# A change to a kernel

A Trainium2 kernel in Tile for eight cores. Each change is traced through the code before it is run; then its result is given, and at the end why.

## The inputs

From the reference program:

~~~python
kernel_name = 'mk_sandwich_d1_jaxref_r4_f5bb2b'
~~~

The reference program's inputs, by name, type and shape, before any split over the cores:

~~~text
L0_attn_x: bfloat16 [8, 512, 256]
L0_attn_Wqk_t: bfloat16 [256, 256]
L0_attn_Wv_t: bfloat16 [256, 256]
L0_attn_Wo_t: bfloat16 [256, 256]
L0_attn_tau_t: bfloat16 [16, 1, 1]
L0_attn_Wqk_c: bfloat16 [256, 256]
L0_attn_Wv_c: bfloat16 [256, 256]
L0_attn_Wo_c: bfloat16 [256, 256]
L0_attn_tau_c: bfloat16 [8, 1, 1]
L0_attn_ln1_w: bfloat16 [256]
L0_attn_ln1_b: bfloat16 [256]
L0_attn_ln2_w: bfloat16 [256]
L0_attn_ln2_b: bfloat16 [256]
L0_attn_gamma1: bfloat16 [256]
L0_attn_gamma2: bfloat16 [256]
L0_ffn_w_router: bfloat16 [256, 8]
L0_ffn_w1: bfloat16 [8, 256, 1024]
L0_ffn_b1: bfloat16 [8, 1024]
L0_ffn_w2: bfloat16 [8, 1024, 256]
L0_ffn_b2: bfloat16 [8, 256]
~~~

## The kernel

This version passes the check below.

~~~python
import concourse.bass as bass
from concourse import mybir
BF = mybir.dt.bfloat16
F = mybir.dt.float32
U32 = mybir.dt.uint32
I16 = mybir.dt.int16
I32 = mybir.dt.int32
ET = mybir.EngineType
A = mybir.AluOpType
AF = mybir.ActivationFunctionType
X = mybir.AxisListType.X
EPS = 1e-5
NSB = 8
WHY = "counts of this core's 512 tokens, bounded by construction"
def input_shard_spec():
    return {"L0_attn_x": (("core_a", "core_b", "hbm"), None, None)}
def kernel(tc, ins, outs):
    nc = tc.nc
    with tc.tile_pool(name="cp", bufs=1) as cp, tc.tile_pool(name="sp", bufs=2) as sp:
        ap_cm = tc.tile_pool(name="ap", bufs=2)
        wp = ap_cm.__enter__()
        pp_cm = tc.tile_pool(name="pp", bufs=1, space=bass.MemoryType.PSUM)
        pp = pp_cm.__enter__()
        n_ps = [0]
        def big(dt=F):
            n_ps[0] += 1
            return pp.tile([128, 1024 if dt == F else 2048], dt, name=f"big{n_ps[0]}", tag="big", bufs=3)
        def sm(dt=F):
            n_ps[0] += 1
            return pp.tile([128, 512 if dt == F else 1024], dt, name=f"sm{n_ps[0]}", tag="sm", bufs=2)
        nc.scalar.preload_act_table_set("natural_log_exp_and_others")
        x = cp.tile([128, 4, 256], BF, name="x")
        nc.sync.dma_start(out=x[:], in_=ins["L0_attn_x"][0].rearrange("(t p) d -> p t d", p=128))
        rows = cp.tile([88, 128], BF, name="rows")
        tau_b = cp.tile([128, 16], BF, name="tau_b")
        nc.sync.dma_start(out=tau_b[:], in_=ins["L0_attn_tau_t"].rearrange("h a b -> (a b h)").partition_broadcast(128))
        for i, n in enumerate(["L0_attn_ln1_w", "L0_attn_ln1_b", "L0_attn_ln2_w", "L0_attn_ln2_b"]):
            nc.sync.dma_start(out=rows[64 + 2 * i : 66 + 2 * i, :], in_=ins[n].rearrange("(k p) -> k p", p=128))
        nc.sync.dma_start(out=rows[0:64, :], in_=ins["L0_ffn_b1"].rearrange("e (m p) -> (e m) p", p=128))
        nc.sync.dma_start(out=rows[72:88, :], in_=ins["L0_ffn_b2"].rearrange("e (k p) -> (e k) p", p=128))
        def loadw(name, dst):
            nc.sync.dma_start(out=dst, in_=ins[name].rearrange("(k p) e -> p k e", p=128))
        wt = wp.tile([128, 2, 512], BF, name="wt", bufs=1)
        loadw("L0_attn_Wqk_t", wt[:, :, 0:256])
        loadw("L0_attn_Wv_t", wt[:, :, 256:512])
        wo_t = wp.tile([128, 2, 264], BF, name="wo_t", bufs=1)
        loadw("L0_attn_Wo_t", wo_t[:, :, 0:256])
        gam = wp.tile([128, 2, 256], BF, name="gam", bufs=1)
        nc.sync.dma_start(out=gam[:, 0, :], in_=ins["L0_attn_gamma1"][:].partition_broadcast(128))
        nc.sync.dma_start(out=gam[:, 1, :], in_=ins["L0_attn_gamma2"][:].partition_broadcast(128))
        wqk_c = wp.tile([128, 2, 256], BF, name="wqk_c", bufs=1)
        loadw("L0_attn_Wqk_c", wqk_c[:])
        wv_c = wp.tile([128, 2, 256], BF, name="wv_c", bufs=1)
        loadw("L0_attn_Wv_c", wv_c[:])
        wo_c = wp.tile([128, 2, 264], BF, name="wo_c", bufs=1)
        loadw("L0_attn_Wo_c", wo_c[:, :, 0:256])
        tauc_b = cp.tile([128, 8], BF, name="tauc_b")
        nc.sync.dma_start(out=tauc_b[:], in_=ins["L0_attn_tau_c"].rearrange("h a b -> (a b h)").partition_broadcast(128))
        wr = cp.tile([128, 2, 8], BF, name="wr")
        loadw("L0_ffn_w_router", wr[:])
        w1 = cp.tile([128, 8, 2, 1024], BF, name="w1")
        w2 = cp.tile([128, 8, 8, 256], BF, name="w2")
        for e in range(8):
            nc.sync.dma_start(out=w1[:, e, :, :], in_=ins["L0_ffn_w1"][e].rearrange("(k p) h -> p k h", p=128))
            nc.sync.dma_start(out=w2[:, e, :, :], in_=ins["L0_ffn_w2"][e].rearrange("(k p) h -> p k h", p=128))
        ident = cp.tile([128, 128], BF, name="ident")
        nc.gpsimd.memset(ident[:], 1.0)
        nc.gpsimd.affine_select(out=ident[:], in_=ident[:], compare_op=A.is_equal, fill=0.0, base=0,
                                pattern=[[-1, 128]], channel_multiplier=1)
        epst = cp.tile([128, 1], F, name="epst")
        nc.gpsimd.memset(epst[:], EPS)
        qA = wp.tile([128, 4, 16, 32], BF, name="qA", bufs=1)
        qB = wp.tile([128, 4, 16, 32], BF, name="qB", bufs=1)
        nc.gpsimd.memset(qA[:, :, :, 16:32], 0.0)
        nc.gpsimd.memset(qA[:, :, :, 19:22], 1.0)
        nc.gpsimd.memset(qB[:, :, :, 16:32], 0.0)
        nc.gpsimd.memset(qB[:, :, :, 16:19], 1.0)
        V = wp.tile([128, 4, 16, 17], BF, name="V", bufs=1)
        nc.gpsimd.memset(V[:, :, :, 16:17], 1.0)
        onesF = wp.tile([128, 128], F, name="onesF", bufs=1)
        nc.gpsimd.memset(onesF[:], 1.0)
        cmask = wp.tile([128, 128], F, name="cmask", bufs=1)
        nc.gpsimd.memset(cmask[:], -1e30)
        for hh in range(4):
            nc.gpsimd.memset(cmask[32 * hh : 32 * hh + 32, 32 * hh : 32 * hh + 32], 0.0)
        iota8 = cp.tile([128, 4, 8], F, name="iota8")
        for e in range(8):
            nc.gpsimd.memset(iota8[:, :, e : e + 1], float(e))
        utri = cp.tile([128, 128], BF, name="utri")
        nc.gpsimd.memset(utri[:], 1.0)
        nc.gpsimd.affine_select(out=utri[:], in_=utri[:], compare_op=A.is_gt, fill=0.0, base=0,
                                pattern=[[1, 128]], channel_multiplier=-1)
        onesB = cp.tile([128, 128], BF, name="onesB")
        nc.gpsimd.memset(onesB[:], 1.0)
        iota1 = cp.tile([128, 512], I16, name="iota1")
        nc.gpsimd.iota(iota1[:], pattern=[[1, 512]], base=0, channel_multiplier=0)
        xg = cp.tile([128, 2, 2, 1024], BF, name="xg")
        yeb = [cp.tile([128, 2, 1024], BF, name=f"ye{i}") for i in range(2)]
        def stats(src, name):
            mv = cp.tile([128, 4, 2], F, name="mv" + name)
            for t in range(4):
                st = sp.tile([128, 6], F, name="st", tag="st", bufs=4)
                nc.vector.bn_stats(out=st[:], in_=src(t))
                nc.vector.bn_aggr(out=mv[:, t, :], in_=st[:])
            return mv
        def rstd(var, name):
            r = cp.tile([128, 4, 1], F, name="r" + name)
            nc.scalar.activation(r[:], var, AF.Ln, bias=epst[:])
            nc.scalar.activation(r[:], r[:], AF.Exp, scale=-0.5)
            return r
        mv0 = stats(lambda t: x[:, t, :], "0")
        r0 = rstd(mv0[:, :, 1:2], "0")
        var1 = cp.tile([128, 4, 1], F, name="var1")
        nc.vector.tensor_tensor(out=var1[:], in0=mv0[:, :, 1:2], in1=r0[:], op=A.mult)
        nc.vector.tensor_tensor(out=var1[:], in0=var1[:], in1=r0[:], op=A.mult)
        r1 = rstd(var1[:], "1")
        nc.vector.tensor_tensor(out=r1[:], in0=r1[:], in1=r0[:], op=A.mult)
        st16 = cp.tile([128, 16], F, name="st16")
        nc.vector.tensor_scalar(out=st16[:], in0=tau_b[:], scalar1=-0.25, scalar2=1e-30, op0=A.mult, op1=A.max)
        nc.vector.scalar_tensor_tensor(out=st16[:], in0=tau_b[:], scalar=0.25, in1=st16[:], op0=A.mult, op1=A.max)
        nc.scalar.activation(st16[:], st16[:], AF.Ln)
        nc.scalar.activation(st16[:], st16[:], AF.Exp, scale=0.5)
        for k in range(2):
            wv_ = wt[:, k, 0:256].rearrange("p (h d) -> p h d", d=16)
            nc.vector.tensor_tensor(out=wv_, in0=wv_, in1=st16[:].unsqueeze(2).to_broadcast([128, 16, 16]), op=A.mult)
        for k in range(2):
            nc.gpsimd.tensor_tensor(out=wo_t[:, k, 0:256], in0=wo_t[:, k, 0:256], in1=gam[:, 0, :], op=A.mult)
            nc.gpsimd.tensor_tensor(out=wo_c[:, k, 0:256], in0=wo_c[:, k, 0:256], in1=gam[:, 1, :], op=A.mult)
        vec = cp.tile([128, 88], F, name="vec")
        vps = sm(BF)
        nc.tensor.transpose(vps[:, 0:88], rows[:], ident[0:88, 0:88])
        nc.vector.tensor_copy(out=vec[:], in_=vps[:, 0:88])
        xh = wp.tile([128, 4, 256], BF, name="xh", bufs=1)
        for t in range(4):
            nc.vector.tensor_scalar(out=xh[:, t, :], in0=x[:, t, :], scalar1=mv0[:, t, 0:1], scalar2=r1[:, t, :],
                                    op0=A.subtract, op1=A.mult)
        def ln_transpose(src, iw, ib, name):
            lnT = wp.tile([128, 2, 512], BF, name=name, bufs=1)
            for k in range(2):
                ps = sm(BF)
                for t in range(4):
                    nc.tensor.transpose(ps[:, t * 128 : t * 128 + 128], src[:, t, k * 128 : k * 128 + 128], ident[:])
                if iw is None:
                    nc.vector.tensor_copy(out=lnT[:, k, :], in_=ps[:, 0:512])
                else:
                    nc.vector.tensor_scalar(out=lnT[:, k, :], in0=ps[:, 0:512], scalar1=vec[:, iw + k : iw + k + 1],
                                            scalar2=vec[:, ib + k : ib + k + 1], op0=A.mult, op1=A.add)
            return lnT
        lnT = ln_transpose(xh, 64, 66, "lnT")
        q2 = cp.tile([128, 4, 16], F, name="q2")
        for t in range(4):
            ps = sm()
            for k in range(2):
                nc.tensor.matmul(ps[:], lhsT=lnT[:, k, t * 128 : t * 128 + 128], rhs=wt[:, k, :], start=k == 0, stop=k == 1)
            qs = ps[:, 0:256].rearrange("p (h d) -> p h d", d=16)
            nc.scalar.copy(out=qA[:, t, :, 0:16], in_=qs)
            nc.scalar.copy(out=qB[:, t, :, 0:16], in_=qs)
            nc.vector.tensor_copy(out=V[:, t, :, 0:16], in_=ps[:, 256:512].rearrange("p (h d) -> p h d", d=16))
            sq = wp.tile([128, 16, 16], F, name="sq", tag="sq")
            nc.vector.tensor_tensor(out=sq[:], in0=qA[:, t, :, 0:16], in1=qA[:, t, :, 0:16], op=A.mult)
            nc.vector.reduce_sum(out=q2[:, t, :], in_=sq[:], axis=X)
        rem = cp.tile([128, 4, 16], F, name="rem")
        nc.vector.tensor_scalar(out=q2[:], in0=q2[:], scalar1=-0.5, scalar2=None, op0=A.mult)
        nc.vector.tensor_copy(out=qA[:, :, :, 16:17].rearrange("p t h o -> p t (h o)"), in_=q2[:])
        nc.vector.tensor_tensor(out=rem[:], in0=q2[:], in1=qA[:, :, :, 16:17].rearrange("p t h o -> p t (h o)"), op=A.subtract)
        nc.vector.tensor_copy(out=qA[:, :, :, 17:18].rearrange("p t h o -> p t (h o)"), in_=rem[:])
        nc.vector.tensor_tensor(out=rem[:], in0=rem[:], in1=qA[:, :, :, 17:18].rearrange("p t h o -> p t (h o)"), op=A.subtract)
        nc.vector.tensor_copy(out=qA[:, :, :, 18:19].rearrange("p t h o -> p t (h o)"), in_=rem[:])
        nc.vector.tensor_copy(out=qB[:, :, :, 19:22].rearrange("p t h o -> p (t h) o"),
                              in_=qA[:, :, :, 16:19].rearrange("p t h o -> p (t h) o"))
        aT = wp.tile([128, 4, 512], BF, name="aT", bufs=1)
        bT = wp.tile([128, 4, 512], BF, name="bT", bufs=1)
        for gp in range(2):
            for src, dst in ((qA, aT), (qB, bT)):
                ps = sm(BF)
                for gi in range(2):
                    for t in range(4):
                        nc.tensor.transpose(
                            ps[:, gi * 512 + t * 128 : gi * 512 + t * 128 + 128],
                            src[:, t, (2 * gp + gi) * 4 : (2 * gp + gi) * 4 + 4, :].rearrange("p h d -> p (h d)"), ident[:])
                nc.vector.tensor_copy(out=dst[:, 2 * gp : 2 * gp + 2, :].rearrange("p g n -> p (g n)"), in_=ps[:])
        y0h = wp.tile([128, 4, 256], BF, name="y0h", bufs=1)
        y0l = wp.tile([128, 4, 256], BF, name="y0l", bufs=1)
        Xc = cp.tile([128, 4, 8], F, name="Xc")
        XR = cp.tile([128, 4, 8], F, name="XR")
        csb = cp.tile([128, 8], F, name="csb")
        tauc = cp.tile([128, 2], F, name="tauc")
        def side():
            y0 = wp.tile([128, 4, 256], F, name="y0", bufs=1)
            for t in range(4):
                nc.vector.tensor_scalar(out=y0[:, t, :], in0=x[:, t, :], scalar1=mv0[:, t, 0:1], scalar2=r0[:, t, :],
                                        op0=A.subtract, op1=A.mult)
                nc.gpsimd.tensor_copy(out=y0h[:, t, :], in_=y0[:, t, :])
                nc.gpsimd.tensor_tensor(out=y0l[:, t, :], in0=y0[:, t, :], in1=y0h[:, t, :], op=A.subtract)
            nc.gpsimd.memset(xg[:, :, :, 512:1024], 0.0)
            for i in range(2):
                nc.gpsimd.memset(yeb[i][:], 0.0)
            for hh in range(4):
                nc.vector.tensor_scalar(out=tauc[32 * hh : 32 * hh + 32, :], in0=tauc_b[32 * hh : 32 * hh + 32, hh:8:4],
                                        scalar1=2.0 * 512.0 ** -0.5, scalar2=None, op0=A.mult)
            xT = ln_transpose(x, None, None, "xT")
            ps = sm()
            for t in range(4):
                for k in range(2):
                    nc.tensor.matmul(ps[:, t * 8 : t * 8 + 8], lhsT=xT[:, k, t * 128 : t * 128 + 128], rhs=wr[:, k, :],
                                     start=k == 0, stop=k == 1)
            for k in range(2):
                nc.tensor.matmul(ps[:, 32:40], lhsT=onesB[:], rhs=wr[:, k, :], start=k == 0, stop=k == 1)
            nc.vector.tensor_copy(out=csb[:], in_=ps[:, 32:40])
            for t in range(4):
                nc.vector.tensor_scalar(out=XR[:, t, :], in0=csb[:], scalar1=mv0[:, t, 0:1], scalar2=None, op0=A.mult)
            nc.vector.tensor_tensor(out=Xc[:].rearrange("p t e -> p (t e)"), in0=ps[:, 0:32],
                                    in1=XR[:].rearrange("p t e -> p (t e)"), op=A.subtract)
            nc.vector.tensor_tensor(out=XR[:], in0=Xc[:], in1=r0[:].to_broadcast([128, 4, 8]), op=A.mult)
            for w in (wo_t, wo_c):
                wT = wp.tile([128, 2, 256], BF, name="wT", tag="wT")
                ps = sm(BF)
                for k in range(2):
                    for j in range(2):
                        nc.tensor.transpose(ps[:, j * 256 + k * 128 : j * 256 + k * 128 + 128], w[:, k, j * 128 : j * 128 + 128], ident[:])
                nc.vector.tensor_copy(out=wT[:].rearrange("p j d -> p (j d)"), in_=ps[:, 0:512])
                ps = sm()
                for k in range(2):
                    for j in range(2):
                        nc.tensor.matmul(ps[:, k * 8 : k * 8 + 8], lhsT=wT[:, j, k * 128 : k * 128 + 128], rhs=wr[:, j, :],
                                         start=j == 0, stop=j == 1)
                nc.vector.tensor_copy(out=w[:, :, 256:264], in_=ps[:, 0:16].rearrange("p (k e) -> p k e", e=8))
        att = wp.tile([128, 4, 256], BF, name="att", bufs=1)
        for g in range(4):
            if g == 1:
                side()
            av = sm()
            avv = av[:, 0:272].rearrange("p (t h d) -> p t h d", t=4, h=4)
            for hp in range(2):
                Es = []
                for jb in range(4):
                    ps = big()
                    for i in range(2):
                        o = 32 * (2 * hp + i)
                        nc.tensor.matmul(ps[:, i * 512 : i * 512 + 512], lhsT=aT[o : o + 32, g, jb * 128 : jb * 128 + 128],
                                         rhs=bT[o : o + 32, g, :], start=True, stop=True)
                    E = wp.tile([128, 2, 512], BF, name="E", tag="E", bufs=10)
                    nc.scalar.activation(E[:].rearrange("p a n -> p (a n)"), ps[:], AF.Exp, scale=2.0)
                    Es.append(E)
                for i in range(2):
                    for ib in range(4):
                        for jb in range(4):
                            nc.tensor.matmul(avv[:, ib, 2 * hp + i, :], lhsT=Es[jb][:, i, ib * 128 : ib * 128 + 128],
                                             rhs=V[:, jb, 4 * g + 2 * hp + i, :], start=jb == 0, stop=jb == 3)
            rc = wp.tile([128, 4, 4, 1], F, name="rc", tag="rc")
            nc.vector.reciprocal(out=rc[:], in_=avv[:, :, :, 16:17])
            nc.vector.tensor_tensor(out=att[:, :, g * 64 : g * 64 + 64].rearrange("p t (h d) -> p t h d", h=4),
                                    in0=avv[:, :, :, 0:16], in1=rc[:].to_broadcast([128, 4, 4, 16]), op=A.mult)
        Yb = [big(), big()]
        def Yv(t, n=256):
            return Yb[t // 2][:, (t % 2) * 512 : (t % 2) * 512 + n]
        attT = wp.tile([128, 2, 512], BF, name="attT", bufs=1)
        for k in range(2):
            ps = sm(BF)
            for t in range(4):
                nc.tensor.transpose(ps[:, t * 128 : t * 128 + 128], att[:, t, k * 128 : k * 128 + 128], ident[:])
            nc.vector.tensor_copy(out=attT[:, k, 0:256], in_=ps[:, 0:256])
            nc.scalar.copy(out=attT[:, k, 256:512], in_=ps[:, 256:512])
        def lnstats(src, name, h, mv, r, nmr):
            for t in (2 * h, 2 * h + 1):
                st = sp.tile([128, 6], F, name="st", tag="st", bufs=4)
                nc.vector.bn_stats(out=st[:], in_=src(t))
                nc.vector.bn_aggr(out=mv[:, t, :], in_=st[:])
            hs = slice(2 * h, 2 * h + 2)
            nc.scalar.activation(r[:, hs, :], mv[:, hs, 1:2], AF.Ln, bias=epst[:])
            nc.scalar.activation(r[:, hs, :], r[:, hs, :], AF.Exp, scale=-0.5)
            nc.vector.scalar_tensor_tensor(out=nmr[:, hs, :], in0=mv[:, hs, 0:1], scalar=-1.0, in1=r[:, hs, :], op0=A.mult, op1=A.mult)
        def lntiles(name):
            return (cp.tile([128, 4, 2], F, name="mv" + name), cp.tile([128, 4, 1], F, name="r" + name),
                    cp.tile([128, 4, 1], F, name="nm" + name))
        def normalise(t, out, src, mv, r, nmr):
            if t % 2 == 0:
                nc.vector.tensor_scalar(out=out, in0=src, scalar1=mv[:, t, 0:1], scalar2=r[:, t, :], op0=A.subtract, op1=A.mult)
            else:
                nc.scalar.activation(out, src, AF.Identity, scale=r[:, t, :], bias=nmr[:, t, :])
        ln2 = lntiles("2")
        lcT = wp.tile([128, 2, 512], BF, name="lcT", bufs=1)
        qc = wp.tile([128, 4, 256], BF, name="qc", bufs=1)
        gb = big()
        for h in range(2):
            for t in (2 * h, 2 * h + 1):
                ts = slice(t * 128, t * 128 + 128)
                nc.tensor.matmul(Yv(t), lhsT=ident[:], rhs=y0h[:, t, :], start=True, stop=False, skip_group_check=True)
                nc.tensor.matmul(Yv(t), lhsT=ident[:], rhs=y0l[:, t, :], start=False, stop=False, skip_group_check=True)
                for k in range(2):
                    nc.tensor.matmul(Yv(t, 264), lhsT=attT[:, k, ts], rhs=wo_t[:, k, :], start=False, stop=k == 1, skip_group_check=True)
            lnstats(Yv, "2", h, *ln2)
        for h in range(2):
            for t in (2 * h, 2 * h + 1):
                normalise(t, xh[:, t, :], Yv(t), *ln2)
            ps = sm(BF)
            for k in range(2):
                for t in (2 * h, 2 * h + 1):
                    o = k * 256 + (t - 2 * h) * 128
                    nc.tensor.transpose(ps[:, o : o + 128], xh[:, t, k * 128 : k * 128 + 128], ident[:])
            nc.vector.tensor_scalar(out=lcT[:, 0, h * 256 : h * 256 + 256], in0=ps[:, 0:256], scalar1=vec[:, 68:69],
                                    scalar2=vec[:, 70:71], op0=A.mult, op1=A.add)
            nc.scalar.activation(lcT[:, 1, h * 256 : h * 256 + 256], ps[:, 256:512], AF.Identity, scale=vec[:, 69:70], bias=vec[:, 71:72])
            qps = sm()
            for i in range(2):
                t = 2 * h + i
                for k in range(2):
                    nc.tensor.matmul(qps[:, i * 256 : i * 256 + 256], lhsT=lcT[:, k, t * 128 : t * 128 + 128], rhs=wqk_c[:, k, :],
                                     start=k == 0, stop=k == 1)
            nc.vector.tensor_copy(out=qc[:, 2 * h, :], in_=qps[:, 0:256])
            nc.scalar.copy(out=qc[:, 2 * h + 1, :], in_=qps[:, 256:512])
        gps = gb[:, 0:256]
        for t in range(4):
            for m in range(2):
                ms = slice(m * 128, m * 128 + 128)
                nc.tensor.matmul(gps[:, ms], lhsT=qc[:, t, ms], rhs=qc[:, t, ms], start=t == 0 and m == 0, stop=t == 3, skip_group_check=True)
        GI = wp.tile([128, 2, 128], F, name="GI", bufs=1)
        nc.vector.scalar_tensor_tensor(out=GI[:], in0=gps.rearrange("p (m c) -> p m c", m=2), scalar=-0.5,
                                       in1=ident[:].unsqueeze(1).to_broadcast([128, 2, 128]), op0=A.mult, op1=A.mult)
        nc.tensor.matmul(gps, lhsT=onesF[:], rhs=GI[:].rearrange("p m c -> p (m c)"), start=False, stop=True, skip_group_check=True)
        vT = wp.tile([128, 2, 512], BF, name="vT", bufs=1)
        for m in range(2):
            ps = sm() if m == 0 else gb[:, 512:1024]
            for k in range(2):
                nc.tensor.matmul(ps[:], lhsT=wv_c[:, k, m * 128 : m * 128 + 128], rhs=lcT[:, k, :], start=k == 0, stop=k == 1)
            nc.scalar.copy(out=vT[:, m, :], in_=ps[:])
        L = wp.tile([128, 2, 128], F, name="L", bufs=1)
        for m in range(2):
            nc.vector.scalar_tensor_tensor(out=L[:, m, :], in0=gps[:, m * 128 : m * 128 + 128], scalar=tauc[:, m : m + 1], in1=cmask[:],
                                           op0=A.mult, op1=A.add)
        nmx = cp.tile([128, 2], F, name="nmx")
        nc.vector.tensor_reduce(out=nmx[:], in_=L[:], axis=X, op=A.max, negate=True)
        Pc = wp.tile([128, 2, 128], BF, name="Pc", bufs=1)
        den = cp.tile([128, 2], F, name="den")
        PW = wp.tile([128, 2, 264], BF, name="PW", bufs=1)
        for m in range(2):
            nc.scalar.activation(Pc[:, m, :], L[:, m, :], AF.Exp, bias=nmx[:, m : m + 1], accum_out=den[:, m : m + 1])
            nc.vector.reciprocal(out=den[:, m : m + 1], in_=den[:, m : m + 1])
            nc.vector.tensor_scalar(out=Pc[:, m, :], in0=Pc[:, m, :], scalar1=den[:, m : m + 1], scalar2=None, op0=A.mult)
            ps = sm()
            nc.tensor.matmul(ps[:, 0:264], lhsT=Pc[:, m, :], rhs=wo_c[:, m, :], start=True, stop=True)
            if m == 0:
                nc.vector.tensor_copy(out=PW[:, m, :], in_=ps[:, 0:264])
            else:
                nc.scalar.copy(out=PW[:, m, :], in_=ps[:, 0:264])
        ln3, ln4 = lntiles("3"), lntiles("4")
        mv3, r3, nm3 = ln3
        mv4, r4, nm4 = ln4
        lgs = wp.tile([128, 4, 8], F, name="lgs", bufs=1)
        mc = wp.tile([128, 4, 8], F, name="mc", bufs=1)
        mx = cp.tile([128, 4, 8], F, name="mx")
        mi = cp.tile([128, 4, 8], U32, name="mi")
        x1 = cp.tile([128, 4, 256], F, name="x1")
        zh = cp.tile([128, 4, 256], BF, name="zh")
        for h in range(2):
            for t in (2 * h, 2 * h + 1):
                for m in range(2):
                    nc.tensor.matmul(Yv(t, 264), lhsT=vT[:, m, t * 128 : t * 128 + 128], rhs=PW[:, m, :], start=False, stop=m == 1,
                                     skip_group_check=True)
            lnstats(Yv, "3", h, *ln3)
        for h in range(2):
            hs = slice(2 * h, 2 * h + 2)
            ext = Yb[h][:].rearrange("p (t n) -> p t n", t=2)[:, :, 256:264]
            nc.vector.tensor_tensor(out=mc[:, hs, :], in0=mv3[:, hs, 0:1].to_broadcast([128, 2, 8]),
                                    in1=csb[:].unsqueeze(1).to_broadcast([128, 2, 8]), op=A.mult)
            nc.vector.tensor_tensor(out=mc[:, hs, :], in0=XR[:, hs, :], in1=mc[:, hs, :], op=A.subtract)
            nc.vector.tensor_tensor(out=mc[:, hs, :], in0=ext, in1=mc[:, hs, :], op=A.add)
            nc.vector.tensor_tensor(out=mc[:, hs, :], in0=mc[:, hs, :], in1=r3[:, hs, :].to_broadcast([128, 2, 8]), op=A.mult)
            nc.vector.tensor_tensor(out=lgs[:, hs, :], in0=mc[:, hs, :], in1=Xc[:, hs, :], op=A.add)
            for t in (2 * h, 2 * h + 1):
                nc.vector.max_with_indices(out_max=mx[:, t, :], out_indices=mi[:, t, :], in_=lgs[:, t, :])
        ss = cp.tile([128, 4, 2, 2, 8], BF, name="ss")
        sf = cp.tile([128, 4, 2, 8], F, name="sf")
        mif = cp.tile([128, 4, 2], F, name="mif")
        nc.vector.tensor_copy(out=mif[:], in_=mi[:, :, 0:2])
        ib = mif[:].unsqueeze(3).to_broadcast([128, 4, 2, 8])
        iota8b = iota8[:].unsqueeze(2).to_broadcast([128, 4, 2, 8])
        nc.vector.tensor_tensor(out=ss[:, :, 0, :, :], in0=iota8b, in1=ib, op=A.is_equal)
        nc.vector.tensor_tensor(out=ss[:, :, 1, :, :], in0=iota8b, in1=ib, op=A.is_gt)
        for t in range(4):
            nc.vector.scalar_tensor_tensor(out=x1[:, t, :], in0=Yv(t), scalar=r3[:, t, :], in1=x[:, t, :], op0=A.mult, op1=A.add)
        for h in range(2):
            lnstats(lambda t: x1[:, t, :], "4", h, *ln4)
            for t in (2 * h, 2 * h + 1):
                normalise(t, zh[:, t, :], x1[:, t, :], *ln4)
        pr = cp.tile([128, 4, 8], F, name="pr")
        ps_ = cp.tile([128, 4, 1], F, name="ps_")
        gw = cp.tile([128, 4, 2], F, name="gw")
        nc.vector.tensor_tensor(out=pr[:], in0=mx[:], in1=mx[:, :, 0:1].to_broadcast([128, 4, 8]), op=A.subtract)
        nc.vector.tensor_tensor(out=pr[:], in0=pr[:], in1=r4[:].to_broadcast([128, 4, 8]), op=A.mult)
        nc.scalar.activation(pr[:], pr[:], AF.Exp)
        nc.vector.reduce_sum(out=ps_[:], in_=pr[:], axis=X)
        nc.vector.reciprocal(out=ps_[:], in_=ps_[:])
        nc.vector.tensor_tensor(out=gw[:], in0=pr[:, :, 0:2], in1=ps_[:].to_broadcast([128, 4, 2]), op=A.mult)
        nc.scalar.preload_act_table_set("gelu_apprx_tanh_and_others")
        pp_cm.__exit__(None, None, None)
        ap_cm.__exit__(None, None, None)
        ap_cm = tc.tile_pool(name="fw", bufs=2, reuse_waits="tile")
        wp = ap_cm.__enter__()
        pp_cm = tc.tile_pool(name="fp", bufs=1, space=bass.MemoryType.PSUM, reuse_waits="tile")
        fp = pp_cm.__enter__()
        def ft(tag, bufs, dt=F):
            n_ps[0] += 1
            return fp.tile([128, 512 if dt == F else 1024], dt, name=f"f{n_ps[0]}", tag=tag, bufs=bufs)
        pos = ft("t", 2)
        for i in range(4):
            nc.tensor.matmul(pos[:, 64:96], lhsT=onesB[:], rhs=ss[:, i].rearrange("p a j e -> p (a j e)"), start=i == 0,
                             stop=i == 3, skip_group_check=True)
        cnti = cp.tile([1, 32], I32, name="cnti")
        cntf = cp.tile([1, 32], F, name="cntf")
        nc.vector.tensor_copy(out=cntf[:], in_=pos[0:1, 64:96])
        nc.vector.tensor_tensor(out=cnti[:, 8:16], in0=cntf[:, 0:8], in1=cntf[:, 8:16], op=A.add)
        nc.vector.tensor_scalar(out=cnti[:, 8:16], in0=cnti[:, 8:16], scalar1=1.0, scalar2=None, op0=A.max)
        nc.vector.tensor_copy(out=cnti[:, 0:8], in_=cntf[:, 0:8])
        nc.vector.tensor_copy(out=cnti[:, 16:32], in_=cntf[:, 16:32])
        pos2 = ft("y", 2)
        pv = pos2[:, 0:64].rearrange("p (t a) -> p t a", t=4)
        sq = ss[:].rearrange("p t a j e -> p t a (j e)")
        nc.tensor.matmul(pv, lhsT=utri[:], rhs=sq[:, :, 0, :], start=True, stop=False, skip_group_check=True)
        for i in range(1, 4):
            nc.tensor.matmul(pv[:, i:4, :], lhsT=onesB[:], rhs=sq[:, 0 : 4 - i, 0, :], start=False, stop=False, skip_group_check=True)
        for i in range(4):
            nc.tensor.matmul(pv, lhsT=onesB[:], rhs=sq[:, i, 1, :].unsqueeze(1).to_broadcast([128, 4, 16]), start=False, stop=i == 3,
                             skip_group_check=True)
        nc.vector.tensor_tensor(out=sf[:].rearrange("p t j e -> p t (j e)"), in0=pv, in1=sq[:, :, 0, :], op=A.mult)
        gg = cp.tile([128, 4, 2], F, name="gg")
        nc.vector.reduce_sum(out=gg[:], in_=sf[:], axis=X)
        P = wp.tile([128, 2, 4, 512], BF, name="P", bufs=1)
        Pw = wp.tile([128, 2, 4, 512], BF, name="Pw", bufs=1)
        for j in range(2):
            for t in range(4):
                nc.vector.tensor_scalar(out=P[:, j, t, :], in0=iota1[:], scalar1=gg[:, t, j : j + 1], scalar2=None, op0=A.is_equal)
            for k in range(2):
                ps = ft("h", 4)
                for t in range(4):
                    nc.tensor.matmul(ps[:], lhsT=zh[:, t, k * 128 : k * 128 + 128], rhs=P[:, j, t, :], start=t == 0, stop=t == 3)
                if k == 0:
                    nc.vector.tensor_copy(out=xg[:, k, j, 0:512], in_=ps[:])
                else:
                    nc.scalar.copy(out=xg[:, k, j, 0:512], in_=ps[:])
        def regs(lo, engines, mn, mx_):
            return nc.values_load_multi_w_load_instructions(cnti[0:1, lo : lo + 8], engines=engines, min_val=mn, max_val=mx_,
                                                            skip_runtime_bounds_check_because=WHY)[1]
        cT_ = regs(8, [ET.PE, ET.Activation, ET.DVE], 1, 512)
        cA = regs(0, [ET.DVE], 0, 512)
        sA = regs(16, [ET.DVE], 0, 512)
        sB = regs(24, [ET.DVE], 0, 512)
        shp = {}
        for key, eng in (("pe", nc.tensor), ("act", nc.scalar), ("dve", nc.vector)):
            shp[key] = [eng.shape_register(e) for e in range(8)]
            for e0 in range(0, 8, 4):
                eng.move_shape(shp[key][e0 : e0 + 4], [[(1, cT_[e])] for e in range(e0, e0 + 4)])
        PT = wp.tile([128, NSB, 512], BF, name="PTs", bufs=1)
        yS = wp.tile([128, 2, 2, 1024], BF, name="yS", bufs=1)
        for e in range(8):
            hT = wp.tile([128, 8, 512], BF, name="hT", tag="hT", bufs=2)
            pe, ac, dv = shp["pe"][e], shp["act"][e], shp["dve"][e]
            xe = wp.tile([128, 2, 1024], BF, name="xe", tag="xe", bufs=3)
            nc.vector.tensor_copy(out=xe[:, :, 0:512], in_=xg[:, :, 0, bass.ds(sA[e], 512)])
            nc.vector.tensor_copy(out=xe[:, :, bass.ds(cA[e], 512)], in_=xg[:, :, 1, bass.ds(sB[e], 512)])
            for m in range(8):
                ps = ft("h", 4)
                for k in range(2):
                    nc.tensor.matmul(ps[:].shape_from_register(pe), lhsT=w1[:, e, k, m * 128 : m * 128 + 128],
                                     rhs=xe[:, k, 0:512].shape_from_register(pe), start=k == 0, stop=k == 1)
                nc.scalar.activation(hT[:, m, :].shape_from_register(ac), ps[:].shape_from_register(ac), AF.Gelu_apprx_tanh,
                                     bias=vec[:, e * 8 + m : e * 8 + m + 1])
            ye = yeb[e % 2]
            for k in range(2):
                yps = ft("y", 2)
                for m in range(8):
                    nc.tensor.matmul(yps[:].shape_from_register(pe), lhsT=w2[:, e, m, k * 128 : k * 128 + 128],
                                     rhs=hT[:, m, :].shape_from_register(pe), start=m == 0, stop=m == 7)
                nc.vector.tensor_scalar(out=ye[:, k, 0:512].shape_from_register(dv), in0=yps[:].shape_from_register(dv),
                                        scalar1=vec[:, 72 + e * 2 + k : 73 + e * 2 + k], scalar2=None, op0=A.add)
            nc.vector.tensor_copy(out=yS[:, :, 0, bass.ds(sA[e], 512)], in_=ye[:, :, 0:512])
            nc.vector.tensor_copy(out=yS[:, :, 1, bass.ds(sB[e], 512)], in_=ye[:, :, bass.ds(cA[e], 512)])
            nc.vector.tensor_scalar(out=Pw[:, e // 4, e % 4, :], in0=iota1[:], scalar1=gg[:, e % 4, e // 4 : e // 4 + 1],
                                    scalar2=gw[:, e % 4, e // 4 : e // 4 + 1], op0=A.is_equal, op1=A.mult)
            if e == 0:
                for t in range(4):
                    nc.gpsimd.tensor_scalar(out=x1[:, t, :], in0=x1[:, t, :], scalar1=nm3[:, t, :], scalar2=None, op0=A.add)
            if e % 4 == 3:
                for b in range(4):
                    sb = e // 4 * 4 + b
                    tp = ft("t", 2, BF)
                    for i in range(4):
                        nc.tensor.transpose(tp[:, i * 128 : i * 128 + 128], Pw[:, e // 4, i, b * 128 : b * 128 + 128], ident[:])
                    nc.vector.tensor_copy(out=PT[:, sb, :], in_=tp[:, 0:512])
        nc.scalar.preload_act_table_set("natural_log_exp_and_others")
        ysb = wp.tile([128, NSB, 256], BF, name="ysb", bufs=1)
        for sb in range(NSB):
            tps = ft("h", 4, BF)
            for k in range(2):
                nc.tensor.transpose(tps[:, k * 128 : k * 128 + 128], yS[:, k, sb // 4, sb % 4 * 128 : sb % 4 * 128 + 128], ident[:])
            if sb % 2 == 0:
                nc.vector.tensor_copy(out=ysb[:, sb, :], in_=tps[:, 0:256])
            else:
                nc.scalar.copy(out=ysb[:, sb, :], in_=tps[:, 0:256])
        mv5, r5, nm5 = lntiles("5")
        mine = wp.tile([128, 4, 256], BF, name="mine", bufs=1)
        every = wp.tile([128, 4, 8, 256], BF, name="every", bufs=1)
        f5 = wp.tile([128, 4, 256], F, name="f5", bufs=1)
        with tc.collective(replica_groups=[list(range(8))], shared_outs=[every[:]], sems=4) as cc:
            for t in range(4):
                ops = ft("h", 4)
                for sb in range(NSB):
                    nc.tensor.matmul(ops[:, 0:256], lhsT=PT[:, sb, t * 128 : t * 128 + 128], rhs=ysb[:, sb, :],
                                     start=sb == 0, stop=sb == NSB - 1)
                st = sp.tile([128, 6], F, name="st", tag="st", bufs=4)
                nc.vector.bn_stats(out=st[:], in_=ops[:, 0:256])
                nc.vector.bn_aggr(out=mv5[:, t, :], in_=st[:])
                nc.scalar.activation(r5[:, t, :], mv5[:, t, 1:2], AF.Ln, bias=epst[:])
                nc.scalar.activation(r5[:, t, :], r5[:, t, :], AF.Exp, scale=-0.5)
                nc.vector.tensor_scalar(out=f5[:, t, :], in0=ops[:, 0:256], scalar1=mv5[:, t, 0:1], scalar2=r5[:, t, :],
                                        op0=A.subtract, op1=A.mult)
                nc.vector.tensor_tensor(out=mine[:, t, :], in0=f5[:, t, :], in1=x1[:, t, :], op=A.add)
                cc.remote_dma_broadcast_einops(every[:, t], mine[:, t, :], remote_sem=cc.sems[t], repeat="R p f -> S p R f")
            for t in range(4):
                cc.wait_inc(cc.sems[t], 16, acquire=[every[:, t]])
                nc.sync.dma_start(out=outs[0][:, t * 128 : t * 128 + 128, :].rearrange("r p d -> p r d"), in_=every[:, t])
        pp_cm.__exit__(None, None, None)
        ap_cm.__exit__(None, None, None)
~~~

## The check

Each version is built for the chip and then run in the instruction-level simulator with its race detector on. The run must end, and the outputs must be finite and agree with the reference within bounds. A version can fail by a data race, a semaphore race, a deadlock, NaN or inf, wrong values, a read of memory that it has not written, or a refusal by the build. The simulator fills memory that was never written with NaN and refuses most reads of bytes that still belong to an earlier tile. Tile gives a tile its slot at its first write; tiles of one tag take their slots in the order in which the code first writes them, while other ready work may be reordered; a deadlock over slots is found when the kernel is built.

## Change 1, to the kernel above

~~~diff
--- before.py
+++ after.py
@@ -1,5 +1,7 @@
 import concourse.bass as bass
 from concourse import mybir
+from concourse.libnrt import TRN2_NUM_CORES_PER_NODE as NODE
+from concourse.libnrt import PhysicalAddress, get_dma_mask_from_physical, logical_to_physical_core_id
 BF = mybir.dt.bfloat16
 F = mybir.dt.float32
 U32 = mybir.dt.uint32
@@ -12,10 +14,16 @@
 EPS = 1e-5
 NSB = 8
 WHY = "counts of this core's 512 tokens, bounded by construction"
+def phys(logical):
+    return logical_to_physical_core_id(logical, 0, trn_type="TRN2")
+def mask(src, dst):
+    return get_dma_mask_from_physical(phys(src), phys(dst))
 def input_shard_spec():
     return {"L0_attn_x": (("core_a", "core_b", "hbm"), None, None)}
 def kernel(tc, ins, outs):
     nc = tc.nc
+    def behind(inst, prev):
+        tc.add_manual_dep(inst.ins, prev.ins.name, mybir.DependencyInfo(mybir.DependencyClass.NoSync, mybir.DependencyReason.DATA))
     with tc.tile_pool(name="cp", bufs=1) as cp, tc.tile_pool(name="sp", bufs=2) as sp:
         ap_cm = tc.tile_pool(name="ap", bufs=2)
         wp = ap_cm.__enter__()
@@ -388,11 +396,11 @@
         gw = cp.tile([128, 4, 2], F, name="gw")
         nc.vector.tensor_tensor(out=pr[:], in0=mx[:], in1=mx[:, :, 0:1].to_broadcast([128, 4, 8]), op=A.subtract)
         nc.vector.tensor_tensor(out=pr[:], in0=pr[:], in1=r4[:].to_broadcast([128, 4, 8]), op=A.mult)
-        nc.scalar.activation(pr[:], pr[:], AF.Exp)
+        last_exp = nc.scalar.activation(pr[:], pr[:], AF.Exp)
         nc.vector.reduce_sum(out=ps_[:], in_=pr[:], axis=X)
         nc.vector.reciprocal(out=ps_[:], in_=ps_[:])
         nc.vector.tensor_tensor(out=gw[:], in0=pr[:, :, 0:2], in1=ps_[:].to_broadcast([128, 4, 2]), op=A.mult)
-        nc.scalar.preload_act_table_set("gelu_apprx_tanh_and_others")
+        behind(nc.scalar.preload_act_table_set("gelu_apprx_tanh_and_others"), last_exp)
         pp_cm.__exit__(None, None, None)
         ap_cm.__exit__(None, None, None)
         ap_cm = tc.tile_pool(name="fw", bufs=2, reuse_waits="tile")
@@ -463,7 +471,7 @@
                 for k in range(2):
                     nc.tensor.matmul(ps[:].shape_from_register(pe), lhsT=w1[:, e, k, m * 128 : m * 128 + 128],
                                      rhs=xe[:, k, 0:512].shape_from_register(pe), start=k == 0, stop=k == 1)
-                nc.scalar.activation(hT[:, m, :].shape_from_register(ac), ps[:].shape_from_register(ac), AF.Gelu_apprx_tanh,
+                last_gelu = nc.scalar.activation(hT[:, m, :].shape_from_register(ac), ps[:].shape_from_register(ac), AF.Gelu_apprx_tanh,
                                      bias=vec[:, e * 8 + m : e * 8 + m + 1])
             ye = yeb[e % 2]
             for k in range(2):
@@ -487,7 +495,8 @@
                     for i in range(4):
                         nc.tensor.transpose(tp[:, i * 128 : i * 128 + 128], Pw[:, e // 4, i, b * 128 : b * 128 + 128], ident[:])
                     nc.vector.tensor_copy(out=PT[:, sb, :], in_=tp[:, 0:512])
-        nc.scalar.preload_act_table_set("natural_log_exp_and_others")
+        lnexp = nc.scalar.preload_act_table_set("natural_log_exp_and_others")
+        behind(lnexp, last_gelu)
         ysb = wp.tile([128, NSB, 256], BF, name="ysb", bufs=1)
         for sb in range(NSB):
             tps = ft("h", 4, BF)
@@ -510,14 +519,20 @@
                 st = sp.tile([128, 6], F, name="st", tag="st", bufs=4)
                 nc.vector.bn_stats(out=st[:], in_=ops[:, 0:256])
                 nc.vector.bn_aggr(out=mv5[:, t, :], in_=st[:])
-                nc.scalar.activation(r5[:, t, :], mv5[:, t, 1:2], AF.Ln, bias=epst[:])
+                behind(nc.scalar.activation(r5[:, t, :], mv5[:, t, 1:2], AF.Ln, bias=epst[:]), lnexp)
                 nc.scalar.activation(r5[:, t, :], r5[:, t, :], AF.Exp, scale=-0.5)
                 nc.vector.tensor_scalar(out=f5[:, t, :], in0=ops[:, 0:256], scalar1=mv5[:, t, 0:1], scalar2=r5[:, t, :],
                                         op0=A.subtract, op1=A.mult)
                 nc.vector.tensor_tensor(out=mine[:, t, :], in0=f5[:, t, :], in1=x1[:, t, :], op=A.add)
-                cc.remote_dma_broadcast_einops(every[:, t], mine[:, t, :], remote_sem=cc.sems[t], repeat="R p f -> S p R f")
-            for t in range(4):
-                cc.wait_inc(cc.sems[t], 16, acquire=[every[:, t]])
+                for arm in tc.SwitchCoreId([ET.Pool], n=NODE):
+                    core = arm.logical % 8
+                    base = arm.logical - core
+                    dst = PhysicalAddress.from_phys(phys(base))
+                    cc.remote_dma(every[:, t, core, :], mine[:, t, :], remote_sem=cc.sems[t], pid=dst.pnc, routing_id=dst.rid,
+                                  dma_engine_mask=mask(base + core, base))
+                    if core == 0:
+                        cc.wait_inc(cc.sems[t], sum(mask(base + c, base).bit_count() for c in range(8)), acquire=[every[:, t]])
+            for t in range(4):
                 nc.sync.dma_start(out=outs[0][:, t * 128 : t * 128 + 128, :].rearrange("r p d -> p r d"), in_=every[:, t])
         pp_cm.__exit__(None, None, None)
         ap_cm.__exit__(None, None, None)
~~~

### Trace

1. The hunks in order.
 - Imports: `TRN2_NUM_CORES_PER_NODE as NODE`, `PhysicalAddress` and two address helpers.
 - New helpers `phys` and `mask`, and `behind`, which adds a NoSync edge.
 - `last_exp` names the Exp on `pr`; the gelu table preload is put behind it.
 - `last_gelu` names each Gelu; the last is expert 7, m=7.
 - `lnexp` is put behind `last_gelu`.
 - The four Ln activations on `mv5` are put behind `lnexp`.
 - The broadcast of `mine[:, t, :]` is replaced by a per-core switch on Pool, with one `cc.remote_dma` into `every[:, t, core, :]` of the base core. `cc.wait_inc` moves into the arm `core == 0`, and its count changes from 16 to a sum of mask bits. The four output stores stay outside the switch. No pool tag, PSUM bank or tile shape changes.

2. The ordering edges. Can any of them form a cycle? `last_exp` is written before the gelu preload, `last_gelu` before `lnexp`, and `lnexp` before each Ln. Every edge runs from earlier to later code on ScalarE, whose queue the Trainium skill's page "TensorE: Matmul & The Clock Gate" calls strict FIFO. No edge points backwards. The Exp on `r5` reads what Ln wrote, so it follows too. At loop exit `last_gelu` holds e=7, m=7. The scalar copies into `ysb` may fall on either side of `lnexp`. The page "ScalarE: Activation LUTs" says that copy is in every set, so those copies are unaffected. These edges change order only.

3. Values at `mine`. `f5[:, t, :]` is (ops − mean)·r5, then `x1` is added. None of those lines changes. For t=0 and for t=3 the producer of `mine[:, t, :]` is the vector add, and the remote DMA in the arm reads it through the tile. That read is covered by Tile's dependency tracking.

4. The switch arms. `n=NODE` arms are built, with `arm.logical` running over the node. For eight cores, logical 0 gives core 0, base 0; logical 3 gives core 3, base 0; logical 7 gives core 7, base 0. All eight send to `phys(0)`. The slices on the receiver are `every[:, t, 0, :]` to `every[:, t, 7, :]`, which are disjoint. Each transfer is 128 partitions × 256 bf16, 512 bytes per partition, matching `mine[:, t, :]` in shape and dtype. On the receiver nothing overlaps.

5. Semaphore count on core 0. The old wait was 16 for eight broadcasts. The new wait is the sum over c of `mask(base + c, base).bit_count()`, and each sender uses `dma_engine_mask=mask(base + core, base)`. Could the two disagree? For c=3 the sender's mask is `mask(3, 0)`, and the same term stands in the sum; the same holds for c=0 and c=7. If each engine in the mask adds one, the total matches exactly. How `cc.remote_dma` increments is not printed, but the sum follows the masks used. Each t has its own semaphore, so t=0's increments cannot meet t=1's wait.

6. Can the wait inside the t loop hang? On core 0 the Pool arm at t=0 sends its own slice, then waits for eight senders. Cores 1 to 7 take arms with no `cc.wait_inc`, so their t=0 sends depend on their own `mine` and on the readiness of the cores in the replica group. After core 0's Pool is released it goes on to t=1, and so to t=3. Nothing that core 0 needs from a peer depends on core 0's later Pool work. No cycle appears in the printed lines.

7. Order of the store on core 0. `cc.wait_inc(..., acquire=[every[:, t]])` marks the arrival. The store `in_=every[:, t]` comes after the switch and reads the same tile region, so Tile has a dependency to honour. For core 0, all eight slices have landed before the read.

8. The same store on core 3. Which instruction writes core 3's own `every[:, 0, 0:8, :]` before `nc.sync.dma_start(out=outs[0]..., in_=every[:, t])`? The old broadcast, with `repeat="R p f -> S p R f"`, came from every core with one unconditional wait, so each core received eight slices. Now the only line that fills `every` is `cc.remote_dma(every[:, t, core, :], ...)`, whose destination is `pid=dst.pnc`, `routing_id=dst.rid` for `phys(base)`, which is core 0. Core 3's arm writes core 0's SBUF, not its own. No memset of `every` exists.

9. Is the store guarded on core 3? The last loop, `for t in range(4):`, stands outside `for arm in tc.SwitchCoreId(...)`, at the indentation of the collective body. It has no core condition. So cores 1 to 7 each issue four stores of 128 × 8 × 256 elements from `every`, and all of those elements lack a writer on that core. The removed broadcast took away the arrival that made the read valid there.

10. What do those bytes hold? `every` belongs to pool `fw`, opened after `ap` was released. Its 4·8·256·2 = 16384 bytes per partition may lie over old attention tiles such as `E` or `qA`, or over bytes never written. In the first case the bytes still belong to an earlier tile and the simulator refuses the read; in the second they are NaN. Tile's own trace would likely not expose this.

11. Could cores 1 to 7 be outside the comparison? How outputs are gathered per core is not printed. The read itself, however, happens on every core at run time, and this store's read of unwritten memory fails the check whether or not the result is compared.

12. Weighing. The edges, the disjoint slices, the count and the Pool wait all close on core 0. The store on cores 1 to 7 reads `every` with no local writer on any schedule. The first failure expected is the store at t=0 on one of those cores, met as a read of unwritten or stale bytes. A pass would need those cores' reads to go unnoticed.

Verdict before the run: it reads memory that it has not written, or goes out of bounds (chance of passing: 24 in 100).

### Result

The version read memory that it had not written, or went out of bounds.

~~~text
concourse.bass_interp.WorkerFailure: Worker process crashed during simulation: 5 (exit code 1), 6 (exit code 1)
Worker 5 raised RuntimeError: Attempt to read data for sbuf tensor every_1797 (id: 170) accessed memory that's potentially conflicting with
- wT_516 (line 224, id: 72)
- attT_855 (line 265, id: 100)
- lcT_873 (line 290, id: 104)
~~~

## Trying a fix

Steps 8 to 10 found this fault. Workers 5 and 6 are among the cores whose `every` has no local writer; `every_1797` (id 170), read by the unguarded store, lies over bytes of `wT_516`, `attT_855` and `lcT_873`, tiles of the closed pool `ap`.

~~~diff
--- before.py
+++ after.py
@@ -533,6 +533,8 @@
                     if core == 0:
                         cc.wait_inc(cc.sems[t], sum(mask(base + c, base).bit_count() for c in range(8)), acquire=[every[:, t]])
-            for t in range(4):
-                nc.sync.dma_start(out=outs[0][:, t * 128 : t * 128 + 128, :].rearrange("r p d -> p r d"), in_=every[:, t])
+            for arm in tc.SwitchCoreId([ET.Pool], n=NODE):
+                if arm.logical % 8 == 0:
+                    for t in range(4):
+                        nc.gpsimd.dma_start(out=outs[0][:, t * 128 : t * 128 + 128, :].rearrange("r p d -> p r d"), in_=every[:, t])
         pp_cm.__exit__(None, None, None)
         ap_cm.__exit__(None, None, None)
~~~

Only the base core, which receives all eight slices, now reads `every`, after the announced counts. The stores move to Pool because the switch branches on Pool, and all four sends stand before them, so no send waits on a store. Two risks remain: the comparison may want `outs[0]` from cores 1 to 7, which write nothing now, or the semaphore count hidden by the first fault may be wrong. The guard follows the gather's own design. Chance of passing: 66 in 100.

The patched version passed the check.

The run confirms that core 0 alone may store `every`, and that the check accepts `outs[0]` unwritten on cores 1 to 7; it was not run on a chip. The patch cures the fault and keeps the gather. It gives up the SyncE queue for the stores, and places all four behind all four sends on Pool, where the failing version let a store overlap later sends. The arm `core == 0`, after `cc.wait_inc`, is another place for the store; that was not run.

## Why change 1 failed

The deciding rule is in the check's text: most reads of bytes that still belong to an earlier tile are refused, this store's among them. The wait gave core 5 no protection. The announcement sits in the arm `core == 0`; a reader after the switch waits for the largest count announced in any arm, and the join pads the other arms up to it, so core 5's store is let through without any arrival. Before the change, the broadcast delivered eight slices to every core, and the unconditional `cc.wait_inc` with `acquire=[every[:, t]]` held the store for them.

On a chip (not run), the old bytes would simply be stored by cores 1 to 7.

The trace in hindsight. Steps 8 and 9 decided it: core 3, standing for cores 1 to 7, has no local writer of `every`, and the store has no core condition. Step 10 added the earlier-tile reading, which the message confirms, though with other tiles of `ap` than its examples `E` and `qA`.

Step 6 is false in "After core 0's Pool is released it goes on to t=1": by default `cc.wait_inc` executes nothing and holds no engine, so Pool never waits there. For the same reason "then waits for eight senders" in step 6 and "the Pool wait" in step 12 are false. No hang follows either way. Step 5's one increment per mask engine was an assumption on unprinted behaviour; the patched version passed with that count unchanged. Step 11's doubt is settled on both sides: the failing read stopped the run whether or not those outputs are compared, and the patched version passed although cores 1 to 7 no longer write `outs[0]`.

To carry over. When an all-to-all broadcast becomes a push to one core, check each unconditional later read of the receive buffer on the cores that no longer receive: either some line writes those bytes there or the read is confined to the receiving core, since a join that pads the wait supplies no data.
